# Flamingo block: gated cross-attention, routed refinement and expert feed-forward stages

A Trainium2 kernel in raw Bass, and a series of changes to it. Each change is traced through the code, then its result is given.

The kernel gives each engine its own instruction stream over 2048 tokens, handled as four chunks of 512 or eight batches of 256, and orders the streams with counted semaphores. A projection loop normalises x into xn, transposes it and forms q, k and v. Then q and k are split into three bf16 parts, which SP sends through DRAM into the stacked operands qs and ks. In the attention loop PE computes scores by query for batch b + 1, from which DVE takes maxima, while it computes scores by key for batch b, which ACT exponentiates and `weigh_values` multiplies by v_aug into `o[0]` and `o[1]`. DVE normalises these into attnT and adds the projected result to x. Later stages follow the same pattern for a routed refinement, a second attention and an expert feed-forward layer, with Pool computing the rstd values and weight splits.

## The inputs

The reference program's inputs, by name, type and shape:

~~~text
x: float32 [8, 256, 128]
ctx_1024: float32 [8, 256, 128]
g_xattn: float32 [2]
g_ffn: float32 [2]
L0_xattn_Wq: float32 [128, 128]
L0_xattn_bq: float32 [128]
L0_xattn_Wk: float32 [128, 128]
L0_xattn_bk: float32 [128]
L0_xattn_Wv: float32 [128, 128]
L0_xattn_bv: float32 [128]
L0_xattn_Wo: float32 [128, 128]
L0_xattn_bo: float32 [128]
L0_ffn_integration_weight: float32 [128]
L0_ffn_mu: float32 [128]
L0_ffn_router_w1: float32 [128, 32]
L0_ffn_router_b1: float32 [32]
L0_ffn_router_w2: float32 [32, 8]
L0_ffn_router_b2: float32 [8]
L0_ffn_halt_w1: float32 [128, 32]
L0_ffn_halt_b1: float32 [32]
L0_ffn_halt_w2: float32 [32, 1]
L0_ffn_halt_b2: float32 [1]
L0_ffn_expert_w1: float32 [8, 256, 64]
L0_ffn_expert_b1: float32 [8, 64]
L0_ffn_expert_w2: float32 [8, 64, 384]
L0_ffn_expert_b2: float32 [8, 384]
L0_ffn_shared_w1: float32 [256, 64]
L0_ffn_shared_b1: float32 [64]
L0_ffn_shared_w2: float32 [64, 384]
L0_ffn_shared_b2: float32 [384]
L0_ffn_shared_weight: float32 []
L0_ffn_refine_w1: float32 [128, 256]
L0_ffn_refine_b1: float32 [256]
L0_ffn_refine_w2: float32 [256, 128]
L0_ffn_refine_b2: float32 [128]
L1_ffn_Wr: float32 [128, 8]
L1_ffn_br: float32 [8]
L1_ffn_W1: float32 [8, 128, 512]
L1_ffn_b1: float32 [8, 512]
L1_ffn_W2: float32 [8, 128, 512]
L1_ffn_b2: float32 [8, 512]
L1_ffn_W3: float32 [8, 512, 128]
L1_ffn_b3: float32 [8, 128]
~~~

## The kernel

This version passes the check below. Parts that the changes do not touch are left out, as marked.

~~~python
from contextlib import ExitStack
import concourse.bass as bass
from concourse import mybir
F32 = mybir.dt.float32
F32R = mybir.dt.float32r
BF16 = mybir.dt.bfloat16
U32 = mybir.dt.uint32
U16 = mybir.dt.uint16
F8 = mybir.dt.float8e4
ALU = mybir.AluOpType
ACT = mybir.ActivationFunctionType
AX = mybir.AxisListType
B, S, D = 8, 256, 128
T = B * S
P = 128
NT = T // P
CH = 512
NC = T // CH
TC = CH // P
BC = CH // S
H, HD = 16, 8
PAIRS = H // 2
GROUPS = H // 4
ROWS = 6 * HD
EPS = 1e-5
E = 8
HID = 64
DT = 0.1
FF = 512
MT = FF // P
ONE_BF16 = 0x3F80
CAP = 40.0
class Chain:
    def __init__(self, engine, semaphore):
        self.engine, self.semaphore, self.n = engine, semaphore, 0
    def then(self, instruction):
        instruction.then_inc(self.semaphore, 1)
        self.n += 1
    def wait(self):
        self.engine.wait_ge(self.semaphore, self.n)
def flamingo(nc, a, out):
    ctx = ExitStack()
    with ctx:
        def sb(name, shape, dt=F32):
            return ctx.enter_context(nc.sbuf_tensor(name, shape, dt))
        def sem(name):
            return ctx.enter_context(nc.semaphore(name))
# ... lines 48 to 85 left out
        def sa(name, shape, dt=F32):
            return stage_a.enter_context(nc.sbuf_tensor(name, shape, dt))
# ... lines 88 to 104 left out
        max_rest = sa("max_rest", [P, PAIRS, 2, 2])
        max_parts = sa("max_parts", [P, 2, PAIRS, 2, 3], BF16)
        sumsT = sa("sumsT", [P, CH // 32, 32])
        recip = sa("recip", [P, CH // 32])
        recips = sa("recips", [P, 2, S])
        attnT = sa("attnT", [P, BC, GROUPS, S])
        def parts_view(memory):
            return memory[:, 0:3 * CH].bitcast(BF16).rearrange("p (s r n) -> p s r n", s=2, r=3)
        parts_of = [parts[:], parts_view(attnT[:].rearrange("p b g q -> p (b g q)")),
                    parts_view(probs[:, 1].rearrange("p h k q -> p (h k q)")), parts[:]]
        stage_a.close()
        stage_b = ExitStack()
        def sm(name, shape, dt=F32):
            return stage_b.enter_context(nc.sbuf_tensor(name, shape, dt))
        hidden = sm("hidden", [P, 2, 4, NC, CH])
        hidden_end = nc.sbuf_base
# ... lines 121 to 146 left out
        def sc(name, shape, dt=F32):
            return stage_c.enter_context(nc.sbuf_tensor(name, shape, dt))
# ... lines 149 to 178 left out
        stacked = nc.dram_tensor("stacked", [2, D, 6, T], BF16).ap()
        bank = [ctx.enter_context(nc.psum_tensor(f"bank{i}", [P, CH], F32)) for i in range(8)]
# ... lines 181 to 191 left out
        xb_ready = sem("xb_ready")
        xn_ready = sem("xn_ready")
        xT_psum = sem("xT_psum")
        xT_ready = sem("xT_ready")
        qkv_psum = sem("qkv_psum")
        qk_high = sem("qk_high")
        qk_used = sem("qk_used")
        v_ready = sem("v_ready")
        parts_ready = sem("parts_ready")
        stacked_out = [sem(f"stacked_out{c}") for c in range(NC)]
        stacks_in = [sem(f"stacks_in{c}") for c in range(NC)]
        ks_zero = sem("ks_zero")
        v_aug_ready = sem("v_aug_ready")
# ... lines 205 to 278 left out
        N_CONSTS = 9
        N_WEIGHTS = 23
        block = ctx.enter_context(nc.Block())
        def chunk(c):
            return slice(c * CH, (c + 1) * CH)
        def gate_use(it, c):
            return (4 + 3 * it) * c + 4 * NC * it
        @block.sync
        def _(sp):
            xv = a["x"].rearrange("(t p) f -> p t f", p=P)
            sp.dma_start(x[:, 0:TC, :], xv[:, 0:TC, :]).then_inc(x_in[0], 16)
            for dst, src in ((ident, a["ident"]), (wqT, a["wqT"]), (wkT, a["wkT"]), (wvT, a["wvT"])):
                sp.dma_start(dst[:], src).then_inc(consts_in, 16)
            sp.dma_start(ctxT[:], a["ctxT"]).then_inc(ctx_in, 16)
            for c in range(1, NC):
                sp.dma_start(x[:, c * TC:(c + 1) * TC, :], xv[:, c * TC:(c + 1) * TC, :]).then_inc(x_in[c], 16)
            for dst, src in ((rw1, "rw1"), (rw2, "rw2"), (rb1, "rb1"), (ew1, "ew1"), (eb1, "eb1"), (ew2, "ew2"), (eb2, "eb2"),
                             (choice_rows, "choice_rows"), (sw1, "sw1"), (sb1, "sb1"), (sw2, "sw2"), (sb2, "sb2"), (hw2, "hw2"),
                             (mu, "mu"), (iota24, "iota24"), (fw1, "fw1"), (fb1, "fb1"), (fw2, "fw2")):
                sp.dma_start(dst[:], a[src]).then_inc(weights_in, 16)
            for dst, src in ((rb2, "rb2"), (hb2, "hb2"), (iw, "iw"), (fb2, "fb2")):
                sp.dma_start(dst[:], a[src].partition_broadcast(P)).then_inc(weights_in, 16)
            sp.dma_start(shared_w[:, 0:1], a["shared_w"].partition_broadcast(P)).then_inc(weights_in, 16)
            for c in range(NC):
                sp.wait_ge(parts_ready, c + 1)
                pc = parts_of[c]
                for s, r0, r1, lo in ((0, 0, 3, 0), (0, 3, 4, 2), (0, 4, 6, 1)):
                    sp.dma_start(stacked[s, :, r0:r1, chunk(c)], pc[:, s, lo:lo + r1 - r0, :]).then_inc(stacked_out[c], 16)
                for r0, r1, part in ((0, 3, 2), (3, 5, 1), (5, 6, 0)):
                    sp.dma_start(stacked[1, :, r0:r1, chunk(c)],
                                 pc[:, 1, part:part + 1, :].to_broadcast([P, r1 - r0, CH])).then_inc(stacked_out[c], 16)
                sp.wait_ge(stacked_out[c], 96)
                sp.wait_ge(ks_zero, c + 1)
                for h in range(2):
                    rows = slice(ROWS * h, ROWS * h + ROWS)
                    view = stacked.rearrange("s (p a d) r n -> s a (d r) p n", a=2, d=HD)
                    sp.dma_start(qs[rows, :, chunk(c)], view[0, h, :, :, chunk(c)]).then_inc(stacks_in[c], 16)
                    sp.dma_start(ks[rows, :, h, chunk(c)], view[1, h, :, :, chunk(c)]).then_inc(stacks_in[c], 16)
                    sp.dma_start(ks[96:102, :, h, chunk(c)].bitcast(U16), a["max_rows"][h].rearrange("r (p n) -> r p n", p=PAIRS)).then_inc(stacks_in[c], 16)
            sp.wait_ge(x1_ready, B)
            sp.dma_start(choice_sel.bitcast(U16), a["choice_sel"]).then_inc(selectors_in, 16)
            sp.dma_start(weight_sel, a["weight_sel"]).then_inc(selectors_in, 16)
# ... lines 321 to 325 left out
            for dst, src in ((wr, a["wr"]), (br, a["br"].partition_broadcast(P)), (b12, a["b12"]), (b3, a["b3"]), (iota8, a["iota8"])):
                sp.dma_start(dst[:], src).then_inc(small2_in, 16)
            for e in range(E):
                if e >= 2:
                    sp.wait_ge(down_psum, NC * (e - 1))
                    sp.wait_ge(w12_ready, e - 1)
                sp.dma_start(w12[:, e % 2, 0, :], a["w1"][e]).then_inc(w_in[e], 16)
                sp.dma_start(w12[:, e % 2, 1, :], a["w2"][e]).then_inc(w_in[e], 16)
# ... lines 334 to 340 left out
        def _(pool):
# ... lines 342 to 346 left out
            def rstd_of(norm):
                for c in range(NC):
                    pool.wait_ge(stats_ready, NC * norm + c + 1)
                    r = rstd[:, c * TC:(c + 1) * TC]
                    steps.then(nc.gpsimd.tensor_scalar(r, meanvar[:, c * TC:(c + 1) * TC, 1], EPS, None, ALU.add))
                    steps.wait()
                    nc.gpsimd.tensor_tensor(r, r, minus_half[:, 0:TC], ALU.pow).then_inc(rstd_ready, 1)
            rstd_of(0)
            pool.wait_ge(bo_gated, 1)
            for c in range(NC):
                pool.wait_ge(xn_ready, c + 1)
                xc = x[:, c * TC:(c + 1) * TC, :]
                nc.gpsimd.tensor_tensor(xc, xc, bo[:].rearrange("p (o f) -> p o f", o=1).to_broadcast([P, TC, D]), ALU.add).then_inc(xb_ready, 1)
            for b in range(B):
                if b % BC == 0:
                    pool.wait_ge(v_ready, b // BC + 1)
                if b >= BC:
                    pool.wait_ge(pv_done, GROUPS * (b - BC + 1))
                nc.gpsimd.tensor_copy(v_aug[:, b % BC, :, :, 0:HD], v_all[:, 2 * b:2 * b + 2, :, :]).then_inc(v_aug_ready, 1)
            pool.wait_ge(weights_in, 16 * N_WEIGHTS)
            for i in range(3):
# ... lines 368 to 380 left out
                    steps.then(nc.gpsimd.tensor_tensor(eb2[:], eb2[:], part, ALU.subtract))
                    steps.wait()
            pool.sem_inc(eb2_ready, 1)
            for i in range(2):
                nc.gpsimd.tensor_tensor(fw2[:, i, :], fw2[:, i, :], iw[:], ALU.mult)
            nc.gpsimd.tensor_tensor(fb2[:], fb2[:], iw[:], ALU.mult).then_inc(fb2_ready, 1)
            rstd_of(1)
            pool.wait_ge(x1_ready, B)
            nc.gpsimd.memset(route, 0.0).then_inc(route_zero, 1)
            for c in range(NC):
                pool.wait_ge(xn_ready, NC + c + 1)
                pool.wait_ge(xT_psum, NC + c + 1)
                pool.wait_ge(fb2_ready, 1)
                xc = xn[:, c * TC:(c + 1) * TC, :]
                steps.then(nc.gpsimd.tensor_tensor(xc, xc, fb2[:].rearrange("p (o f) -> p o f", o=1).to_broadcast([P, TC, D]), ALU.add))
            pool.wait_ge(chosen_ready, 16)
# ... lines 397 to 404 left out
            def split_weights(e):
                pool.wait_ge(w_in[e], 48)
                if e >= 2:
                    pool.wait_ge(up_psum, NC * MT * (e - 1))
                steps.then(nc.gpsimd.tensor_copy(w12_hi[:, e % 2, :, :], w12[:, e % 2, :, :]))
                steps.wait()
                nc.gpsimd.tensor_tensor(w12_lo[:, e % 2, :, :], w12[:, e % 2, :, :], w12_hi[:, e % 2, :, :].bitcast(F32),
                                        ALU.subtract).then_inc(w12_ready, 1)
            pool.wait_ge(x2_ready, NC)
            split_weights(0)
            rstd_of(3)
            for c in range(NC):
                pool.wait_ge(xT_ready, 3 * NC + c + 1)
                pool.wait_ge(xT_hi_ready, c + 1)
                nc.gpsimd.tensor_tensor(xT_lo[:, chunk(c)], xT[:, chunk(c)], xT_hi[:, chunk(c)].bitcast(F32), ALU.subtract).then_inc(xT_lo_ready, 1)
            for e in range(1, E):
                split_weights(e)
        @block.scalar
        def _(act):
            for dst, src in ((qk_bias, a["qk_bias"]), (gates, a["gates"]), (bv, a["bv"].partition_broadcast(P)),
                             (bo, a["bo"].partition_broadcast(P)), (wo, a["wo"])):
                act.dma_start(dst[:], src).then_inc(consts_in, 16)
            act.wait_ge(consts_in, 16 * N_CONSTS)
            nc.scalar.activation(tg[:], gates[:], ACT.Tanh).then_inc(tg_ready, 1)
            for c in range(NC):
                act.wait_ge(xT_psum, c + 1)
                nc.scalar.copy(xT[:, chunk(c)], bank[4 * (c % 2)][:]).then_inc(xT_ready, 1)
                act.wait_ge(qkv_psum, c + 1)
                if c == 3:
                    act.wait_ge(stacked_out[0], 96)
                for s in range(2):
                    if c >= 1:
                        act.wait_ge(qk_used, 2 * (c - 1) + s + 1)
                    ps = bank[4 * (c % 2) + 1 + s]
                    nc.scalar.activation(qk[:, s, :], ps[:], ACT.Identity, bias=qk_bias[:, s:s + 1]).then_inc(qk_high, 1)
                    nc.scalar.activation(parts_of[c][:, s, 2, :], ps[:], ACT.Identity, bias=qk_bias[:, s:s + 1]).then_inc(qk_high, 1)
            for b in range(B):
                for h in range(H):
                    if h < 2:
                        act.wait_ge(maxT_psum, 2 * b + h + 1)
                        src = bank[s1[h][0]][:].bitcast(BF16)[96:102, :].rearrange("r (p n) -> r p n", n=S)
                        nc.scalar.copy(qs[96:102, 4 * h:4 * h + 4, b * S:(b + 1) * S], src).then_inc(maxT_ready, 1)
                    g = GROUPS * b + h // 4
                    act.wait_ge(s2_ready, H * b + h + 1)
                    if h == 4 and b == 0:
                        act.wait_ge(stacked_out[2], 96)
                    if h % 4 == 0 and g >= 2:
                        act.wait_ge(pv_done, g - 1)
                    nc.scalar.activation(probs[:, g % 2, h % 4, :, :], s2[h % 2][:].rearrange("p (k q) -> p k q", k=2), ACT.Exp,
                                         scale=float(HD) ** -0.5).then_inc(exp_done, 1)
            act.wait_ge(weights_in, 16 * N_WEIGHTS)
            for c in range(NC):
                act.wait_ge(xT_psum, NC + c + 1)
                nc.scalar.copy(xT[:, chunk(c)], bank[c][:]).then_inc(xT_ready, 1)
                act.wait_ge(router_psum, c + 1)
                nc.scalar.activation(router_h[:, c, :], bank[4 + c % 2][0:32, :], ACT.Gelu, bias=rb1[:, 0:1]).then_inc(router_h_ready, 1)
            nc.scalar.activation(shared_w[:, 1:2], shared_w[:, 0:1], ACT.Exp, scale=-1.0)
            act.wait_ge(gap_ready, 1)
            nc.scalar.activation(w_first, gap, ACT.Exp).then_inc(exp_gap_ready, 1)
            for c in range(NC):
                act.wait_ge(routeT32_ready, c + 1)
                nc.scalar.copy(routeT[:, c, :], routeT32[:, c, :]).then_inc(routeT_ready, 1)
            for n in range(0, 8 * NC, 2):
                k, j, c = n % 8 // 4, n % 4, n // 8
                act.wait_ge(chosen_psum, n + 1)
                nc.scalar.activation(chosen[:, k, j, c, :], bank[4 + n % 4][:], ACT.Copy, saturate=False).then_inc(chosen_ready, 1)
            for n in range(2 * NC):
                act.wait_ge(weight_psum, n + 1)
                nc.scalar.copy(weight[:, n % 2, n // 2, :], bank[n % 4][:]).then_inc(weight_ready, 1)
            steps = Chain(act, act_step)
            def gelus(it, c):
# ... lines 476 to 485 left out
            def softplus(it, c):
                for k in range(3):
                    u = 3 * (NC * it + c) + k
                    act.wait_ge(capped_ready, u + 1)
                    t = soft[:, k, c % 2, :]
                    steps.then(nc.scalar.activation(t, t, ACT.Exp))
                    steps.wait()
                    nc.scalar.activation(t, t, ACT.Ln, bias=1.0).then_inc(ln_done, 1)
# ... lines 494 to 546 left out
            for n in range(E * NC * MT):
                e, m = n // (NC * MT), n % MT
                act.wait_ge(up_psum, n + 1)
                if n >= 2:
                    act.wait_ge(gated_ready, n - 1)
                nc.scalar.activation(silu_g[:, n % 2, :], bank[2 * (n % 2)][:], ACT.Silu, bias=b12[:, 0, e, m:m + 1]).then_inc(silu_done, 1)
        @block.vector
        def _(dve):
            steps = Chain(dve, dve_step)
            def layer_norm_stats(c):
                for t in range(c * TC, (c + 1) * TC):
                    steps.then(nc.vector.bn_stats(stats[:, t, :], x[:, t, :]))
                steps.wait()
                for t in range(c * TC, (c + 1) * TC):
                    last = nc.vector.bn_aggr(meanvar[:, t, :], stats[:, t, :])
                last.then_inc(stats_ready, 1)
            def layer_norm_apply(c, n):
                dve.wait_ge(rstd_ready, n)
                for t in range(c * TC, (c + 1) * TC):
                    last = nc.vector.tensor_scalar(xn[:, t, :], x[:, t, :], meanvar[:, t, 0:1], rstd[:, t:t + 1],
                                                   ALU.subtract, ALU.mult)
                last.then_inc(xn_ready, 1)
# ... lines 569 to 577 left out
            for c in range(NC):
                dve.wait_ge(qkv_psum, c + 1)
                vb = bank[4 * (c % 2) + 3][:].rearrange("p (t f) -> p t f", f=D)
                nc.vector.tensor_tensor(v_all[:, c * TC:(c + 1) * TC].rearrange("p t h d -> p t (h d)"), vb,
                                        bv[:].rearrange("p (o f) -> p o f", o=1).to_broadcast([P, TC, D]), ALU.add).then_inc(v_ready, 1)
                for s in range(2):
                    pc = parts_of[c][:, s]
                    dve.wait_ge(qk_high, 4 * c + 2 * s + 2)
                    nc.vector.tensor_tensor(rest[:, s, :], qk[:, s, :], pc[:, 2, :], ALU.subtract).then_inc(qk_used, 1)
                    dve.wait_ge(qk_used, 2 * c + s + 1)
                    steps.then(nc.vector.tensor_copy(pc[:, 1, :], rest[:, s, :]))
                    steps.wait()
                    last = nc.vector.tensor_tensor(pc[:, 0, :], rest[:, s, :], pc[:, 1, :], ALU.subtract)
                    if s == 0:
                        steps.then(last)
                last.then_inc(parts_ready, 1)
            def maxima(b, p):
                n = PAIRS * b + p
                dve.wait_ge(s1_ready, n + 1)
                i, j = s1[n % 2]
                for h, bk in enumerate((i, j)):
                    last = nc.vector.tensor_reduce(negmax[:, p, h, :], bank[bk][:].rearrange("p (q k) -> p q k", q=2), AX.X, ALU.max, negate=True)
                last.then_inc(max_done, 1)
            def split_maxima(b):
                dve.wait_ge(max_done, PAIRS * (b + 1))
                if b:
                    dve.wait_ge(maxT_psum, 2 * b)
                hi, mid, lo = (max_parts[:, :, :, :, i].rearrange("p q r h -> p r h q") for i in range(3))
                steps.then(nc.vector.tensor_copy(hi, negmax[:]))
                steps.wait()
                steps.then(nc.vector.tensor_tensor(max_rest[:], negmax[:], hi, ALU.subtract))
                steps.wait()
                steps.then(nc.vector.tensor_copy(mid, max_rest[:]))
                steps.wait()
                nc.vector.tensor_tensor(lo, max_rest[:], mid, ALU.subtract).then_inc(max_parts_ready, 1)
            def normalise(b, half):
                n = 2 * b + half
                dve.wait_ge(pv_done, GROUPS * b + 2 * half + 2)
                if b >= 2 and half == 0:
                    dve.wait_ge(y_psum, b - 1)
                if n == 0:
                    dve.wait_ge(stacked_out[1], 96)
                if n:
                    dve.wait_ge(attn_ready, n)
                steps.then(nc.vector.transpose(sumsT[:].rearrange("p i r -> p (i r)"), o[half][:]))
                steps.wait()
                steps.then(nc.vector.reciprocal(recip[:], sumsT[:, :, HD]))
                steps.wait()
                steps.then(nc.vector.transpose(recips[:].rearrange("p a q -> p (a q)"), recip[:].rearrange("p (i o) -> p i o", o=1).to_broadcast([P, CH // 32, 32])))
                steps.wait()
                nc.vector.tensor_tensor(attnT[:, b % BC, 2 * half:2 * half + 2, :], o[half][:].rearrange("p (a q) -> p a q", a=2),
                                        recips[:], ALU.mult).then_inc(attn_ready, 1)
            def residual(b):
                dve.wait_ge(y_psum, b + 1)
                if b % BC == 0:
                    dve.wait_ge(xb_ready, b // BC + 1)
                xb = x[:, 2 * b:2 * b + 2, :].rearrange("p t f -> p (t f)")
                nc.vector.scalar_tensor_tensor(xb, s2[0][:, 0:2 * D], tg[:, 0:1], xb, ALU.mult, ALU.add).then_inc(x1_ready, 1)
            for p in range(PAIRS):
                maxima(0, p)
            split_maxima(0)
            for b in range(B):
                for p in range(PAIRS):
                    if p == 3 and b > 0:
                        residual(b - 1)
                    if p == 5 and b > 0 and b % BC == 0:
                        dve.wait_ge(x1_ready, b)
                        layer_norm_stats(b // BC - 1)
                    if b + 1 < B:
                        maxima(b + 1, p)
                if b + 1 < B:
                    split_maxima(b + 1)
                normalise(b, 0)
                normalise(b, 1)
            residual(B - 1)
            dve.wait_ge(x1_ready, B)
            layer_norm_stats(NC - 1)
            for c in range(NC):
                layer_norm_apply(c, NC + c + 1)
            dve.wait_ge(logits_psum, 1)
            dve.wait_ge(weights_in, 16 * N_WEIGHTS)
            steps.then(nc.vector.tensor_tensor(logits, bank[6][:, 0:NT * E].rearrange("p (t e) -> p t e", e=E),
                                               rb2[:].rearrange("p (o e) -> p o e", o=1).to_broadcast([P, NT, E]), ALU.add))
            steps.wait()
            for t in range(NT):
                steps.then(nc.vector.max(top[:, t, :], logits[:, t, :]))
            steps.wait()
            for t in range(NT):
                steps.then(nc.vector.max_index(top_at[:, t, :], top[:, t, :], logits[:, t, :]))
            nc.vector.tensor_tensor(gap, top[:, :, 1], top[:, :, 0], ALU.subtract).then_inc(gap_ready, 1)
            steps.wait()
            steps.then(nc.vector.tensor_copy(top_atf, top_at[:, :, 0:2]))
# ... lines 670 to 695 left out
            def mask_first(it, c):
                for j in range(4):
                    e = 4 * (NC * it + c) + j
                    dve.wait_ge(gelu_done, 5 * (NC * it + c) + j + 1)
                    nc.vector.tensor_tensor(hidden[:, 0, j, c, :], unmasked[:, e % 2, :], chosen[:, 0, j, c, :], ALU.mult).then_inc(masked_first, 1)
            def softplus(it, c):
                def capped(k):
                    u = 3 * (NC * it + c) + k
                    dve.wait_ge(soft_psum, u + 1)
                    nc.vector.tensor_scalar(soft[:, k, c % 2, :], bank[2 + u % 3][:], sb2[:, 1:2] if k == 0 else 0.0, CAP,
                                            ALU.add, ALU.min).then_inc(capped_ready, 1)
                def uncapped(k):
                    u = 3 * (NC * it + c) + k
                    dve.wait_ge(ln_done, u + 1)
                    t = soft[:, k, c % 2, :]
                    nc.vector.scalar_tensor_tensor(t, bank[2 + u % 3][:], sb2[:, 1:2] if k == 0 else 0.0, t, ALU.add, ALU.max).then_inc(soft_done, 1)
# ... lines 712 to 717 left out
            def scale_first(c):
                s = [soft[:, k, c % 2, :] for k in range(3)]
                dve.wait_ge(soft_done, 3 * c + 3)
                steps.then(nc.vector.tensor_scalar(s[0], s[0], shared_w[:, 2:3], None, ALU.mult))
                steps.then(nc.vector.tensor_tensor(s[1], s[1], weight[:, 0, c, :], ALU.mult))
                steps.then(nc.vector.tensor_tensor(s[2], s[2], weight[:, 1, c, :], ALU.mult))
# ... lines 724 to 747 left out
            def scale_second(c):
                dve.wait_ge(soft_done, 3 * (NC + c) + 3)
                for k in range(3):
                    sk = soft[:, k, c % 2, :]
                    steps.then(nc.vector.scalar_tensor_tensor(sk, xT[:, chunk(c)], mu[:, 0:1], sk, ALU.subtract, ALU.mult))
            def second_step(c):
# ... lines 754 to 775 left out
                steps.wait()
                nc.vector.tensor_tensor(xc, xc, t[0], ALU.add).then_inc(state_ready, 1)
            for it in range(2):
                for c in range(NC):
# ... lines 780 to 786 left out
            for c in range(NC):
                xc = x[:, c * TC:(c + 1) * TC, :].rearrange("p t f -> p (t f)")
                base = xn[:, c * TC:(c + 1) * TC, :].rearrange("p t f -> p (t f)")
                steps.then(nc.vector.scalar_tensor_tensor(xc, base, tg[:, 2:3], xc, ALU.mult, ALU.add))
                steps.wait()
                dve.wait_ge(refined_psum, c + 1)
                nc.vector.scalar_tensor_tensor(xc, bank[2 + c % 2][:], tg[:, 2:3], xc, ALU.mult, ALU.add).then_inc(x2_ready, 1)
                dve.wait_ge(x2_ready, c + 1)
                layer_norm_stats(c)
            for c in range(NC):
                layer_norm_apply(c, 2 * NC + c + 1)
            def fuse(b):
                dve.wait_ge(exp2_done, b + 1)
                steps.then(nc.vector.reciprocal(sums2[:, b, :], sums2[:, b, :]))
                steps.wait()
                steps.then(nc.vector.tensor_scalar(sums2[:, b, :], sums2[:, b, :], tg[:, 1:2], None, ALU.mult))
                steps.wait()
                dve.wait_ge(fused_psum, b + 1)
                for q in range(2):
                    xt = x[:, 2 * b + q, :]
                    last = nc.vector.scalar_tensor_tensor(xt, bank[4 + b % 2][:, q * D:(q + 1) * D], sums2[:, b, q:q + 1], xt, ALU.mult, ALU.add)
                last.then_inc(x3_ready, 1)
            for b in range(B + 2):
                if b < B:
                    dve.wait_ge(scores_psum, b + 1)
                    nc.vector.tensor_reduce(negmax2[:, b, :], bank[b % 2][:].rearrange("p (q k) -> p q k", q=2), AX.X, ALU.max,
                                            negate=True).then_inc(negmax2_ready, 1)
                if b > 1:
                    fuse(b - 2)
                    if b % BC == 1:
                        dve.wait_ge(x3_ready, b - 1)
                        layer_norm_stats(b // BC - 1)
            for c in range(NC):
                layer_norm_apply(c, 3 * NC + c + 1)
            dve.wait_ge(small2_in, 16 * 5)
            dve.wait_ge(logits2_psum, 1)
            steps.then(nc.vector.tensor_tensor(logits2[:], bank[6][:, 0:NT * E].rearrange("p (t e) -> p t e", e=E),
                                               br[:].rearrange("p (o e) -> p o e", o=1).to_broadcast([P, NT, E]), ALU.add))
            steps.wait()
            for t in range(NT):
                steps.then(nc.vector.max(top2[:, t, :], logits2[:, t, :]))
            steps.wait()
            for t in range(NT):
                steps.then(nc.vector.max_index(top2_at[:, t, :], top2[:, t, :], logits2[:, t, :]))
            nc.vector.tensor_tensor(gap2[:], top2[:, :, 1], top2[:, :, 0], ALU.subtract).then_inc(gap2_ready, 1)
            steps.wait()
            steps.then(nc.vector.tensor_copy(top2_atf[:], top2_at[:, :, 0:2]))
# ... lines 834 to 857 left out
            def add_expert(k):
                e, c = k // NC, k % NC
                dve.wait_ge(down_psum, k + 1)
                if k >= NC:
                    dve.wait_ge(added, k - NC + 1)
                for t in range(TC):
                    xt = x[:, c * TC + t, :]
                    last = nc.vector.scalar_tensor_tensor(xt, bank[4 + k % 2][:, t * D:(t + 1) * D], share[:, c * TC + t, e:e + 1], xt,
                                                          ALU.mult, ALU.add)
                last.then_inc(added, 1)
# ... lines 868 to 878 left out
        def _(pe):
            pe.wait_ge(consts_in, 16 * N_CONSTS)
            for c in range(NC):
                bk = [bank[4 * (c % 2) + i] for i in range(4)]
                pe.wait_ge(xn_ready, c + 1)
                if c >= 2:
                    pe.wait_ge(qk_high, 4 * (c - 1))
                    pe.wait_ge(v_ready, c - 1)
                for t in range(TC):
                    last = nc.tensor.transpose(bk[0][:, t * P:(t + 1) * P], xn[:, c * TC + t, :], ident[:])
                last.then_inc(xT_psum, 1)
                if c == 0:
                    pe.wait_ge(ctx_in, 16)
# ... lines 892 to 895 left out
                pe.wait_ge(xT_ready, c + 1)
                nc.tensor.matmul(bk[1][:], wqT[:], xT[:, chunk(c)], start=True, stop=True).then_inc(qkv_psum, 1)
            def scores_by_query(b, p):
                n = PAIRS * b + p
                if n >= 2:
                    pe.wait_ge(max_done, n - 1)
                for h in range(2):
                    for q in range(2):
                        last = nc.tensor.matmul(bank[s1[n % 2][h]][:, q * S:(q + 1) * S],
                                                qs[0:96, p, b * S + q * P:b * S + (q + 1) * P],
                                                ks[0:96, p, h, b * S:(b + 1) * S], start=True, stop=True)
                last.then_inc(s1_ready, 1)
            def transpose_maxima(b, half):
                if half == 0:
                    pe.wait_ge(max_parts_ready, b + 1)
                dst = bank[s1[half][0]][:].bitcast(BF16)
                for i in range(4):
                    for q in range(2):
                        last = nc.tensor.transpose(dst[96:102, i * S + q * P:i * S + (q + 1) * P],
                                                   max_parts[:, q, 4 * half + i, :, :].rearrange("p h r -> p (h r)"), identb[:])
                last.then_inc(maxT_psum, 1)
            def scores_by_key(b, h):
                n = H * b + h
                if n >= 2:
                    pe.wait_ge(exp_done, n - 1)
                for k in range(2):
                    last = nc.tensor.matmul(s2[h % 2][:, k * S:(k + 1) * S],
                                            ks[0:102, h // 2, h % 2, b * S + k * P:b * S + (k + 1) * P],
                                            qs[0:102, h // 2, b * S:(b + 1) * S], start=True, stop=True)
                last.then_inc(s2_ready, 1)
            def weigh_values(b, g):
                pe.wait_ge(exp_done, H * b + 4 * g + 4)
                if g % 2 == 0 and b:
                    pe.wait_ge(attn_ready, 2 * (b - 1) + g // 2 + 1)
                for k in range(2):
                    for j in range(4):
                        last = nc.tensor.matmul(o[g // 2][32 * j:32 * j + 32, (g % 2) * S:(g % 2 + 1) * S],
                                                v_aug[:, b % BC, k, 4 * g + j, :], probs[:, g % 2, j, k, :],
                                                start=(k == 0), stop=(k == 1), skip_group_check=True)
                last.then_inc(pv_done, 1)
            def project(b):
                pe.wait_ge(attn_ready, 2 * b + 2)
                for q in range(2):
                    for g in range(GROUPS):
                        last = nc.tensor.matmul(s2[0][:, q * D:(q + 1) * D], attnT[:, b % BC, g, q * P:(q + 1) * P], wo[:, g, :],
                                                start=(g == 0), stop=(g == GROUPS - 1))
                last.then_inc(y_psum, 1)
            pe.wait_ge(qk_high, 4 * NC)
            pe.wait_ge(v_ready, NC)
            pe.wait_ge(stacks_in[0], 96)
            for p in range(PAIRS):
                scores_by_query(0, p)
            for b in range(B):
                transpose_maxima(b, 0)
                transpose_maxima(b, 1)
                if b:
                    weigh_values(b - 1, GROUPS - 1)
                if (b + 1) % BC == 0 and b + 1 < B:
                    pe.wait_ge(stacks_in[(b + 1) // BC], 96)
                pe.wait_ge(v_aug_ready, b + 1)
                for h in range(H):
                    if h in (0, 3, H // 2):
                        pe.wait_ge(maxT_ready, 2 * b + 1 + (h > 0))
                    if h == 6 and b > 0:
                        pe.wait_ge(exp_done, H * b + 5)
                        project(b - 1)
                        pe.wait_ge(x1_ready, b)
                    scores_by_key(b, h)
                    if h % 2 == 1 and b + 1 < B:
                        scores_by_query(b + 1, h // 2)
                    if h % 4 == 1 and h > 4:
                        weigh_values(b, h // 4 - 1)
            weigh_values(B - 1, GROUPS - 1)
            project(B - 1)
            pe.wait_ge(weights_in, 16 * N_WEIGHTS)
            pe.wait_ge(x1_ready, B)
            pe.wait_ge(selectors_in, 32)
            def transpose_tiles(c, src, count, norm):
                pe.wait_ge(xn_ready, NC * norm + c + 1)
                for t in range(TC):
                    last = nc.tensor.transpose(bank[c][:, t * P:(t + 1) * P], src[:, c * TC + t, :], ident[:])
                last.then_inc(count, 1)
            for c in range(NC):
                transpose_tiles(c, xn, xT_psum, 1)
            for c in range(NC):
                pe.wait_ge(xT_ready, NC + c + 1)
                if c >= 2:
                    pe.wait_ge(router_h_ready, c - 1)
                nc.tensor.matmul(bank[4 + c % 2][0:32, :], rw1[:], xT[:, chunk(c)], start=True, stop=True).then_inc(router_psum, 1)
            for c in range(NC):
                pe.wait_ge(router_h_ready, c + 1)
# ... lines 987 to 1029 left out
            def controller(dst, k, part, c):
                cols = slice(part * D, (part + 1) * D)
                if k == 0:
                    return nc.tensor.matmul(dst, sw2[:, cols], shared_h[:, c, :], start=True, stop=True)
                nc.tensor.matmul(dst, eb2_rows[:, k - 1, cols], routeT[:, c, :], start=True, stop=False)
                for j in range(4):
                    last = nc.tensor.matmul(dst, ew2[:, j, cols], hidden[:, k - 1, j, c, :], start=False, stop=(j == 3))
                return last
# ... lines 1038 to 1083 left out
            def transpose_chunk(c, norm, first):
                pe.wait_ge(xn_ready, NC * norm + c + 1)
                for t in range(TC):
                    last = nc.tensor.transpose(bank[first + c][:, t * P:(t + 1) * P], xn[:, c * TC + t, :], ident[:])
                last.then_inc(xT_psum, 1)
# ... lines 1089 to 1096 left out
            for b in range(B + 2):
# ... lines 1098 to 1114 left out
                if b > 1:
                    d = b - 2
                    pe.wait_ge(probsT_ready, d + 1)
                    if d >= 2:
                        pe.wait_ge(x3_ready, d - 1)
                    for q in range(2):
                        for k in range(2):
# ... lines 1122 to 1128 left out
            for c in range(NC):
                pe.wait_ge(xT_ready, 3 * NC + c + 1)
                for t in range(TC):
                    n = c * TC + t
                    last = nc.tensor.matmul(bank[6][:, n * E:(n + 1) * E], xT[:, n * P:(n + 1) * P], wr[:], start=True, stop=True)
            last.then_inc(logits2_psum, 1)
            def up(n):
                e, k, m = n // (NC * MT), n // MT, n % MT
                if n % (NC * MT) == 0:
                    pe.wait_ge(w12_ready, e + 1)
                if n < NC * MT and m == 0:
                    pe.wait_ge(xT_hi_ready, NC)
                    pe.wait_ge(xT_lo_ready, k + 1)
                if n >= 2:
                    pe.wait_ge(gated_ready, n - 1)
                cols, xc = slice(m * P, (m + 1) * P), chunk(k % NC)
                for i in range(2):
                    dst, w_hi, w_lo = bank[2 * (n % 2) + i][:], w12_hi[:, e % 2, i, cols], w12_lo[:, e % 2, i, cols]
                    nc.tensor.matmul(dst, w_hi, xT_hi[:, xc], start=True, stop=False)
                    nc.tensor.matmul(dst, w_hi, xT_lo[:, xc], start=False, stop=False)
                    last = nc.tensor.matmul(dst, w_lo, xT_hi[:, xc], start=False, stop=True)
                last.then_inc(up_psum, 1)
            up(0)
            up(1)
            pe.wait_ge(share_ready, 1)
            for c in range(NC):
                if c >= 2:
                    pe.wait_ge(shareT_ready, c - 1)
                for t in range(TC):
                    last = nc.tensor.transpose(bank[4 + c % 2][0:E, t * P:(t + 1) * P], share[:, c * TC + t, :], ident[:])
# ... lines 1159 to 1166 left out
            pe.wait_ge(shareT_ready, NC)
            def down(k):
                e, c = k // NC, k % NC
                pe.wait_ge(gated_ready, MT * (k + 1))
                if k >= 2:
                    pe.wait_ge(added, k - 1)
                for t in range(TC):
                    for m in range(MT):
                        last = nc.tensor.matmul(bank[4 + k % 2][:, t * D:(t + 1) * D], gated[:, k % 2, m, t * P:(t + 1) * P],
                                                w3[:, e % 2, m, :], start=(m == 0), stop=(m == MT - 1))
                last.then_inc(down_psum, 1)
            for n in range(2, E * NC * MT):
                up(n)
                if n % MT == 1 and n > MT:
                    down(n // MT - 1)
            down(E * NC - 1)
def lay_out(i, np):
    x = i["x"].reshape(T, D)
    context = i["ctx_1024"].reshape(T, D)
    wo = np.zeros((4, 32, GROUPS, D), np.float32)
    wo[:, :HD] = i["L0_xattn_Wo"].reshape(D, GROUPS, 4, HD).transpose(2, 3, 1, 0)
    rows = np.zeros((2, 6, PAIRS * CH), np.uint16)
    rows[0, 0:3] = ONE_BF16
    rows[1, 3:6] = ONE_BF16
    f = {k[len("L0_ffn_"):]: v for k, v in i.items() if k.startswith("L0_ffn_")}
    choice_rows = np.zeros((P, 6), np.float32)
    choice_sel = np.zeros((P, 2, 4, P), np.uint16)
    weight_sel = np.zeros((P, 2, P), np.float32)
    eb2 = np.zeros((P, 3 * D), np.float32)
    for k in range(2):
        for r in range(3):
            choice_rows[32 * k + E * r:32 * k + E * r + E, 3 * k + r] = 1
            eb2[32 * k + E * r:32 * k + E * r + E] = f["expert_b2"]
        for e in range(E):
            choice_sel[32 * k + e, k, e // 2, HID * (e % 2):HID * (e % 2) + HID] = ONE_BF16
        weight_sel[64 + 32 * k, k] = 1
    sw1 = np.zeros((P, 2, 96), np.float32)
    sw1[:, :, :HID] = f["shared_w1"].reshape(2, P, HID).transpose(1, 0, 2)
    sw1[:, 0, HID:] = f["halt_w1"]
    sw2 = np.zeros((96, 3 * D), np.float32)
    sw2[:HID] = f["shared_w2"]
    hw2 = np.zeros((96, P), np.float32)
    hw2[HID:] = f["halt_w2"]
    return {
        "rw1": f["router_w1"], "rw2": f["router_w2"], "rb1": f["router_b1"][:, None], "rb2": f["router_b2"],
        "ew1": f["expert_w1"].transpose(1, 0, 2).reshape(2, P, E * HID).transpose(1, 0, 2),
        "eb1": f["expert_b1"].reshape(4, P).T, "ew2": f["expert_w2"].reshape(4, P, 3 * D).transpose(1, 0, 2),
        "eb2": eb2, "choice_rows": choice_rows, "choice_sel": choice_sel, "weight_sel": weight_sel,
        "sw1": sw1, "sb1": np.concatenate([f["shared_b1"], f["halt_b1"]])[:, None], "sw2": sw2,
        "sb2": f["shared_b2"].reshape(3, P).T, "hw2": hw2, "hb2": f["halt_b2"], "mu": f["mu"][:, None],
        "shared_w": f["shared_weight"].reshape(1), "iota24": np.broadcast_to(np.tile(np.arange(E, dtype=np.float32), 3), (P, 24)),
        "fw1": f["refine_w1"], "fb1": f["refine_b1"].reshape(2, P).T, "fw2": f["refine_w2"].reshape(2, P, D).transpose(1, 0, 2),
        "w1": i["L1_ffn_W1"], "w2": i["L1_ffn_W2"], "w3": i["L1_ffn_W3"].reshape(E, MT, P, D).transpose(0, 2, 1, 3),
        "b12": np.stack([i["L1_ffn_b1"], i["L1_ffn_b2"]]).reshape(2, E, MT, P).transpose(3, 0, 1, 2),
        "b3": i["L1_ffn_b3"], "wr": i["L1_ffn_Wr"], "br": i["L1_ffn_br"],
        "iota8": np.broadcast_to(np.arange(E, dtype=np.float32), (P, E)),
        "iw": f["integration_weight"], "fb2": f["refine_b2"],
        "x": x, "ctx": context, "ctxT": context.T, "ident": np.eye(P, dtype=np.float32),
        "wqT": i["L0_xattn_Wq"].T, "wkT": i["L0_xattn_Wk"].T, "wvT": i["L0_xattn_Wv"].T,
        "wo": wo.reshape(P, GROUPS, D), "max_rows": rows,
        "qk_bias": np.stack([i["L0_xattn_bq"], i["L0_xattn_bk"]], 1),
        "bv": i["L0_xattn_bv"], "bo": i["L0_xattn_bo"],
        "gates": np.broadcast_to(np.concatenate([i["g_xattn"], i["g_ffn"]]), (P, 4)),
    }
_OUTS = [((8, 256, 128), 'float32')]
def kernel(**inputs):
# ... lines 1233 to 1242 left out
    for name, v in arrays.items():
        v = c(v)
        feed[f"in_{name}_dram"] = v
        a[name] = nc.dram_tensor(f"in_{name}_dram", v.shape, _mybir.dt.from_np(v.dtype), kind="ExternalInput").ap()
    out = nc.dram_tensor("out_0_dram", (T, D), F32, kind="ExternalOutput").ap()
# ... lines 1248 to 1251 left out
~~~

## The check

Each version is built for the chip and then run in the instruction-level simulator with its race detector on. The run must end, and the outputs must be finite and agree with the reference within bounds. A version can fail by a data race (a PSUM bank conflict among them), a semaphore race, a deadlock, NaN or inf, wrong values, a read of memory that it has not written, or a refusal by the build. The simulator fills memory that was never written with NaN and refuses most reads of bytes that still belong to an earlier tile.

## Change 1, to the kernel above

~~~diff
--- before.py
+++ after.py
@@ -640,9 +640,12 @@
                 for p in range(PAIRS):
                     if p == 3 and b > 0:
                         residual(b - 1)
-                    if p == 5 and b > 0 and b % BC == 0:
-                        dve.wait_ge(x1_ready, b)
-                        layer_norm_stats(b // BC - 1)
+                    if b > 1 and b % BC == 1:
+                        if p == 1:
+                            dve.wait_ge(x1_ready, b - 1)
+                            layer_norm_stats(b // BC - 1)
+                        if p == 4:
+                            layer_norm_apply(b // BC - 1, NC + b // BC)
                     if b + 1 < B:
                         maxima(b + 1, p)
                 if b + 1 < B:
@@ -652,8 +655,7 @@
             residual(B - 1)
             dve.wait_ge(x1_ready, B)
             layer_norm_stats(NC - 1)
-            for c in range(NC):
-                layer_norm_apply(c, NC + c + 1)
+            layer_norm_apply(NC - 1, 2 * NC)
             dve.wait_ge(logits_psum, 1)
             dve.wait_ge(weights_in, 16 * N_WEIGHTS)
             steps.then(nc.vector.tensor_tensor(logits, bank[6][:, 0:NT * E].rearrange("p (t e) -> p t e", e=E),
@@ -793,8 +795,9 @@
                 nc.vector.scalar_tensor_tensor(xc, bank[2 + c % 2][:], tg[:, 2:3], xc, ALU.mult, ALU.add).then_inc(x2_ready, 1)
                 dve.wait_ge(x2_ready, c + 1)
                 layer_norm_stats(c)
-            for c in range(NC):
-                layer_norm_apply(c, 2 * NC + c + 1)
+                if c:
+                    layer_norm_apply(c - 1, 2 * NC + c)
+            layer_norm_apply(NC - 1, 3 * NC)
             def fuse(b):
                 dve.wait_ge(exp2_done, b + 1)
                 steps.then(nc.vector.reciprocal(sums2[:, b, :], sums2[:, b, :]))
@@ -816,8 +819,10 @@
                     if b % BC == 1:
                         dve.wait_ge(x3_ready, b - 1)
                         layer_norm_stats(b // BC - 1)
-            for c in range(NC):
-                layer_norm_apply(c, 3 * NC + c + 1)
+                    if b % BC == 0 and b > BC:
+                        dve.wait_ge(xT_psum, 3 * NC)
+                        layer_norm_apply(b // BC - 2, 3 * NC + b // BC - 1)
+            layer_norm_apply(NC - 1, 4 * NC)
             dve.wait_ge(small2_in, 16 * 5)
             dve.wait_ge(logits2_psum, 1)
             steps.then(nc.vector.tensor_tensor(logits2[:], bank[6][:, 0:NT * E].rearrange("p (t e) -> p t e", e=E),
~~~

The change moves several layer_norm_apply calls from separate loops into the attention, refinement and fuse loops, so that each chunk of xn is normalised earlier. Two things are to be checked: whether Pool, which runs rstd_of(1) after all its v_aug copies, can raise rstd_ready to NC + 1 while DVE waits inside batch b = 3, and whether each earlier write of xn follows the last read of that chunk.

`rstd_of(0)` leaves `rstd_ready` at 4. The fifth increment belongs to `rstd_of(1)`, which Pool reaches only after eight v_aug copies; the copy for b = 5 waits for `pv_done` 16 and the one for b = 7 for 24. In DVE's batch 3, `layer_norm_apply(0, 5)` stands at p == 4 ahead of `maxima(4, 4)`, so `max_done` is then 36.

At h = 13 of batch 3 PE issues `scores_by_query(4, 6)`, where n = 38 needs `max_done` 37. PE stops there, before `weigh_values(3, 2)`. Batches 0 to 2 gave 12 counts of `pv_done`, and `weigh_values(3, 0)` and `(3, 1)` two more: 14. Pool's copy for b = 5 needs 16, so `rstd_of(1)` never starts, `rstd_ready` stays at 4, and DVE never issues `maxima(4, 4)`. The circle is closed.

The xn writes are ordered: DVE has passed `qkv_psum`, which follows PE's first transposes; each refinement read of `base` is followed by `steps.wait()`; the fuse loop waits for `xT_psum` 12. Nothing there releases the three engines.

Verdict: it deadlocks.

Result: the version deadlocked.

~~~text
DeadlockException: Deadlock detected!
simulate(): machine quiescent with 29 timeline(s) still parked — deadlock:
  core 0 I-145: parked on SemWait { wait: SyncWait { sync_type: semaphore, id: 140, ant_name: Some("x1_ready"), wait_mode: sem_ge_imm, wait_value: Some(8), wait_reg: None }, receive_overhead_ns: 0 }
  core 0 I-2067: parked on SemWait { wait: SyncWait { sync_type: semaphore, id: 108, ant_name: Some("rstd_ready"), wait_mode: sem_ge_imm, wait_value: Some(5), wait_reg: None }, receive_overhead_ns: 7 }
  core 0 I-2068: parked on DeviceAcquire { device: Engine { engine: DVE, component: WAIT_STAGE }, role: OTHER, parts: DeviceParts { mask: 65535, mode: 0 } }
  core 0 I-2069: parked on DeviceAcquire { device: Engine { engine: DVE, component: WAIT_STAGE }, role: OTHER, parts: DeviceParts { mask: 65535, mode: 0 } }
[cut]
~~~

## Change 2, to the kernel above

This one passes the check and is taken as given; some later changes start from it.

~~~diff
--- before.py
+++ after.py
@@ -384,9 +384,9 @@
             for i in range(2):
                 nc.gpsimd.tensor_tensor(fw2[:, i, :], fw2[:, i, :], iw[:], ALU.mult)
             nc.gpsimd.tensor_tensor(fb2[:], fb2[:], iw[:], ALU.mult).then_inc(fb2_ready, 1)
-            rstd_of(1)
             pool.wait_ge(x1_ready, B)
             nc.gpsimd.memset(route, 0.0).then_inc(route_zero, 1)
+            rstd_of(1)
             for c in range(NC):
                 pool.wait_ge(xn_ready, NC + c + 1)
                 pool.wait_ge(xT_psum, NC + c + 1)
@@ -640,9 +640,6 @@
                 for p in range(PAIRS):
                     if p == 3 and b > 0:
                         residual(b - 1)
-                    if p == 5 and b > 0 and b % BC == 0:
-                        dve.wait_ge(x1_ready, b)
-                        layer_norm_stats(b // BC - 1)
                     if b + 1 < B:
                         maxima(b + 1, p)
                 if b + 1 < B:
@@ -650,8 +647,9 @@
                 normalise(b, 0)
                 normalise(b, 1)
             residual(B - 1)
-            dve.wait_ge(x1_ready, B)
-            layer_norm_stats(NC - 1)
+            for c in range(NC):
+                dve.wait_ge(x1_ready, BC * (c + 1))
+                layer_norm_stats(c)
             for c in range(NC):
                 layer_norm_apply(c, NC + c + 1)
             dve.wait_ge(logits_psum, 1)
@@ -791,6 +789,7 @@
                 steps.wait()
                 dve.wait_ge(refined_psum, c + 1)
                 nc.vector.scalar_tensor_tensor(xc, bank[2 + c % 2][:], tg[:, 2:3], xc, ALU.mult, ALU.add).then_inc(x2_ready, 1)
+            for c in range(NC):
                 dve.wait_ge(x2_ready, c + 1)
                 layer_norm_stats(c)
             for c in range(NC):
@@ -806,16 +805,16 @@
                     xt = x[:, 2 * b + q, :]
                     last = nc.vector.scalar_tensor_tensor(xt, bank[4 + b % 2][:, q * D:(q + 1) * D], sums2[:, b, q:q + 1], xt, ALU.mult, ALU.add)
                 last.then_inc(x3_ready, 1)
-            for b in range(B + 2):
+            for b in range(B + 1):
                 if b < B:
                     dve.wait_ge(scores_psum, b + 1)
                     nc.vector.tensor_reduce(negmax2[:, b, :], bank[b % 2][:].rearrange("p (q k) -> p q k", q=2), AX.X, ALU.max,
                                             negate=True).then_inc(negmax2_ready, 1)
-                if b > 1:
-                    fuse(b - 2)
-                    if b % BC == 1:
-                        dve.wait_ge(x3_ready, b - 1)
-                        layer_norm_stats(b // BC - 1)
+                if b > 0:
+                    fuse(b - 1)
+            for c in range(NC):
+                dve.wait_ge(x3_ready, BC * (c + 1))
+                layer_norm_stats(c)
             for c in range(NC):
                 layer_norm_apply(c, 3 * NC + c + 1)
             dve.wait_ge(small2_in, 16 * 5)
@@ -1132,24 +1131,6 @@
                     n = c * TC + t
                     last = nc.tensor.matmul(bank[6][:, n * E:(n + 1) * E], xT[:, n * P:(n + 1) * P], wr[:], start=True, stop=True)
             last.then_inc(logits2_psum, 1)
-            def up(n):
-                e, k, m = n // (NC * MT), n // MT, n % MT
-                if n % (NC * MT) == 0:
-                    pe.wait_ge(w12_ready, e + 1)
-                if n < NC * MT and m == 0:
-                    pe.wait_ge(xT_hi_ready, NC)
-                    pe.wait_ge(xT_lo_ready, k + 1)
-                if n >= 2:
-                    pe.wait_ge(gated_ready, n - 1)
-                cols, xc = slice(m * P, (m + 1) * P), chunk(k % NC)
-                for i in range(2):
-                    dst, w_hi, w_lo = bank[2 * (n % 2) + i][:], w12_hi[:, e % 2, i, cols], w12_lo[:, e % 2, i, cols]
-                    nc.tensor.matmul(dst, w_hi, xT_hi[:, xc], start=True, stop=False)
-                    nc.tensor.matmul(dst, w_hi, xT_lo[:, xc], start=False, stop=False)
-                    last = nc.tensor.matmul(dst, w_lo, xT_hi[:, xc], start=False, stop=True)
-                last.then_inc(up_psum, 1)
-            up(0)
-            up(1)
             pe.wait_ge(share_ready, 1)
             for c in range(NC):
                 if c >= 2:
@@ -1175,10 +1156,24 @@
                         last = nc.tensor.matmul(bank[4 + k % 2][:, t * D:(t + 1) * D], gated[:, k % 2, m, t * P:(t + 1) * P],
                                                 w3[:, e % 2, m, :], start=(m == 0), stop=(m == MT - 1))
                 last.then_inc(down_psum, 1)
-            for n in range(2, E * NC * MT):
-                up(n)
-                if n % MT == 1 and n > MT:
-                    down(n // MT - 1)
+            for n in range(E * NC * MT):
+                e, k, m = n // (NC * MT), n // MT, n % MT
+                if n % (NC * MT) == 0:
+                    pe.wait_ge(w12_ready, e + 1)
+                if n < NC * MT and m == 0:
+                    pe.wait_ge(xT_hi_ready, NC)
+                    pe.wait_ge(xT_lo_ready, k + 1)
+                if n >= 2:
+                    pe.wait_ge(gated_ready, n - 1)
+                cols, xc = slice(m * P, (m + 1) * P), chunk(k % NC)
+                for i in range(2):
+                    up, w_hi, w_lo = bank[2 * (n % 2) + i][:], w12_hi[:, e % 2, i, cols], w12_lo[:, e % 2, i, cols]
+                    nc.tensor.matmul(up, w_hi, xT_hi[:, xc], start=True, stop=False)
+                    nc.tensor.matmul(up, w_hi, xT_lo[:, xc], start=False, stop=False)
+                    last = nc.tensor.matmul(up, w_lo, xT_hi[:, xc], start=False, stop=True)
+                last.then_inc(up_psum, 1)
+                if m == 1 and k > 0:
+                    down(k - 1)
             down(E * NC - 1)
 def lay_out(i, np):
     x = i["x"].reshape(T, D)
~~~

## Change 3, on top of change 2

~~~diff
--- before.py
+++ after.py
@@ -108,10 +108,6 @@
         recip = sa("recip", [P, CH // 32])
         recips = sa("recips", [P, 2, S])
         attnT = sa("attnT", [P, BC, GROUPS, S])
-        def parts_view(memory):
-            return memory[:, 0:3 * CH].bitcast(BF16).rearrange("p (s r n) -> p s r n", s=2, r=3)
-        parts_of = [parts[:], parts_view(attnT[:].rearrange("p b g q -> p (b g q)")),
-                    parts_view(probs[:, 1].rearrange("p h k q -> p (h k q)")), parts[:]]
         stage_a.close()
         stage_b = ExitStack()
         def sm(name, shape, dt=F32):
@@ -195,7 +191,6 @@
         xT_ready = sem("xT_ready")
         qkv_psum = sem("qkv_psum")
         qk_high = sem("qk_high")
-        qk_used = sem("qk_used")
         v_ready = sem("v_ready")
         parts_ready = sem("parts_ready")
         stacked_out = [sem(f"stacked_out{c}") for c in range(NC)]
@@ -301,7 +296,7 @@
             sp.dma_start(shared_w[:, 0:1], a["shared_w"].partition_broadcast(P)).then_inc(weights_in, 16)
             for c in range(NC):
                 sp.wait_ge(parts_ready, c + 1)
-                pc = parts_of[c]
+                pc = parts
                 for s, r0, r1, lo in ((0, 0, 3, 0), (0, 3, 4, 2), (0, 4, 6, 1)):
                     sp.dma_start(stacked[s, :, r0:r1, chunk(c)], pc[:, s, lo:lo + r1 - r0, :]).then_inc(stacked_out[c], 16)
                 for r0, r1, part in ((0, 3, 2), (3, 5, 1), (5, 6, 0)):
@@ -430,14 +425,13 @@
                 act.wait_ge(xT_psum, c + 1)
                 nc.scalar.copy(xT[:, chunk(c)], bank[4 * (c % 2)][:]).then_inc(xT_ready, 1)
                 act.wait_ge(qkv_psum, c + 1)
-                if c == 3:
-                    act.wait_ge(stacked_out[0], 96)
+                if c >= 1:
+                    act.wait_ge(parts_ready, c)
+                    act.wait_ge(stacked_out[c - 1], 96)
                 for s in range(2):
-                    if c >= 1:
-                        act.wait_ge(qk_used, 2 * (c - 1) + s + 1)
                     ps = bank[4 * (c % 2) + 1 + s]
                     nc.scalar.activation(qk[:, s, :], ps[:], ACT.Identity, bias=qk_bias[:, s:s + 1]).then_inc(qk_high, 1)
-                    nc.scalar.activation(parts_of[c][:, s, 2, :], ps[:], ACT.Identity, bias=qk_bias[:, s:s + 1]).then_inc(qk_high, 1)
+                    nc.scalar.activation(parts[:, s, 2, :], ps[:], ACT.Identity, bias=qk_bias[:, s:s + 1]).then_inc(qk_high, 1)
             for b in range(B):
                 for h in range(H):
                     if h < 2:
@@ -446,8 +440,6 @@
                         nc.scalar.copy(qs[96:102, 4 * h:4 * h + 4, b * S:(b + 1) * S], src).then_inc(maxT_ready, 1)
                     g = GROUPS * b + h // 4
                     act.wait_ge(s2_ready, H * b + h + 1)
-                    if h == 4 and b == 0:
-                        act.wait_ge(stacked_out[2], 96)
                     if h % 4 == 0 and g >= 2:
                         act.wait_ge(pv_done, g - 1)
                     nc.scalar.activation(probs[:, g % 2, h % 4, :, :], s2[h % 2][:].rearrange("p (k q) -> p k q", k=2), ACT.Exp,
@@ -581,10 +573,10 @@
                 nc.vector.tensor_tensor(v_all[:, c * TC:(c + 1) * TC].rearrange("p t h d -> p t (h d)"), vb,
                                         bv[:].rearrange("p (o f) -> p o f", o=1).to_broadcast([P, TC, D]), ALU.add).then_inc(v_ready, 1)
                 for s in range(2):
-                    pc = parts_of[c][:, s]
+                    pc = parts[:, s]
                     dve.wait_ge(qk_high, 4 * c + 2 * s + 2)
-                    nc.vector.tensor_tensor(rest[:, s, :], qk[:, s, :], pc[:, 2, :], ALU.subtract).then_inc(qk_used, 1)
-                    dve.wait_ge(qk_used, 2 * c + s + 1)
+                    steps.then(nc.vector.tensor_tensor(rest[:, s, :], qk[:, s, :], pc[:, 2, :], ALU.subtract))
+                    steps.wait()
                     steps.then(nc.vector.tensor_copy(pc[:, 1, :], rest[:, s, :]))
                     steps.wait()
                     last = nc.vector.tensor_tensor(pc[:, 0, :], rest[:, s, :], pc[:, 1, :], ALU.subtract)
@@ -615,8 +607,6 @@
                 dve.wait_ge(pv_done, GROUPS * b + 2 * half + 2)
                 if b >= 2 and half == 0:
                     dve.wait_ge(y_psum, b - 1)
-                if n == 0:
-                    dve.wait_ge(stacked_out[1], 96)
                 if n:
                     dve.wait_ge(attn_ready, n)
                 steps.then(nc.vector.transpose(sumsT[:].rearrange("p i r -> p (i r)"), o[half][:]))
@@ -638,7 +628,7 @@
             split_maxima(0)
             for b in range(B):
                 for p in range(PAIRS):
-                    if p == 3 and b > 0:
+                    if p == 2 and b > 0:
                         residual(b - 1)
                     if b + 1 < B:
                         maxima(b + 1, p)
~~~

The change uses the single buffer parts for all chunks, replaces the qk_used handshake with waits on parts_ready and stacked_out, and calls residual at p == 2. Two things are to be checked: whether DVE and the DMAs have finished with qk and parts before ACT writes the next chunk, and whether PE can reach project(b - 1) without maxima(b + 1, 2), which now follows residual(b - 1).

Six DMAs per chunk read `parts`, each adding 16 to `stacked_out[c]`, so 96 is the full count. For c >= 1 ACT waits for `parts_ready` c and `stacked_out[c - 1]` 96 before it writes qk or parts. On DVE the subtraction that reads `qk[:, s, :]`, the copy into part 1 and the last subtraction of s == 0 all join `steps`, and `steps.wait()` stands before the final subtraction of s == 1, which raises `parts_ready`. Its count therefore covers every use of the chunk on DVE. DVE's next writes into parts wait for `qk_high`, which ACT raises behind those same two waits. No chunk uses attnT or probs as its parts any more, so the waits removed before the exponentials and in `normalise` have no reader left to protect.

At p == 2 of batch b < 7, DVE has issued `maxima(b + 1, 0)` and `(b + 1, 1)`, so `max_done` reaches 8(b + 1) + 2. Before `project(b - 1)` PE issues `scores_by_query(b + 1, 2)` at h = 5, which needs only 8(b + 1) + 1. `project` needs `attn_ready` 2b, raised in DVE's previous iteration, and the exponential of h = 4, which needs `pv_done` 4b from the head of PE's iteration. Batch 7 has no such scores. `y_psum` thus reaches b, `residual` runs, and `x1_ready` releases PE.

Verdict: it passes the check.

Result: the version passed the check.

## Change 4, on top of change 2

~~~diff
--- before.py
+++ after.py
@@ -615,8 +615,6 @@
                 dve.wait_ge(pv_done, GROUPS * b + 2 * half + 2)
                 if b >= 2 and half == 0:
                     dve.wait_ge(y_psum, b - 1)
-                if n == 0:
-                    dve.wait_ge(stacked_out[1], 96)
                 if n:
                     dve.wait_ge(attn_ready, n)
                 steps.then(nc.vector.transpose(sumsT[:].rearrange("p i r -> p (i r)"), o[half][:]))
~~~

The change removes DVE's wait on stacked_out[1] before the first normalise call. Two things are to be checked: whether the DMAs that read parts_of[1], a view of attnT, have completed before normalise(0, 0) writes attnT, and whether the waits behind pv_done for b = 0, which pass through stacks_in[0], also cover those DMAs.

`parts_of[1]` views the first 3 * CH = 1536 fp32 columns of attnT, and `normalise(0, 0)` writes columns 0 to 511. Apart from DVE itself, the readers are SP's six DMAs for c = 1, which bring `stacked_out[1]` to 96. SP executes `sp.wait_ge(stacked_out[c], 96)` for c = 1 before it issues any DMA of c = 2. The Trainium skill's page "DMA: Bandwidth & Descriptors" states that the full increment means the data has landed, so the reads of chunk 1 have ended when chunk 2 starts.

`stacks_in[0]` alone proves only chunk 0, because PE waits for `stacks_in[1]` in batch 1. The cover comes through ACT. `normalise(0, 0)` waits for `pv_done` 2, which needs `weigh_values(0, 1)`; that call waits for `exp_done` 8, so the exponentials of h = 4 to 7 must be complete. Ahead of h = 4 in batch 0 ACT executes `act.wait_ge(stacked_out[2], 96)`.

The chain is `stacked_out[1]`, SP's issue of chunk 2, `stacked_out[2]`, `exp_done`, `pv_done`, DVE. The write to attnT follows the reads with the removed wait gone.

Verdict: it passes the check.

Result: the version passed the check.

## Change 5, on top of change 3

~~~diff
--- before.py
+++ after.py
@@ -433,11 +433,11 @@
                     nc.scalar.activation(qk[:, s, :], ps[:], ACT.Identity, bias=qk_bias[:, s:s + 1]).then_inc(qk_high, 1)
                     nc.scalar.activation(parts[:, s, 2, :], ps[:], ACT.Identity, bias=qk_bias[:, s:s + 1]).then_inc(qk_high, 1)
             for b in range(B):
+                for half in range(2):
+                    act.wait_ge(maxT_psum, 2 * b + half + 1)
+                    src = o[half][:].bitcast(BF16)[96:102, :].rearrange("r (p n) -> r p n", n=S)
+                    nc.scalar.copy(qs[96:102, 4 * half:4 * half + 4, b * S:(b + 1) * S], src).then_inc(maxT_ready, 1)
                 for h in range(H):
-                    if h < 2:
-                        act.wait_ge(maxT_psum, 2 * b + h + 1)
-                        src = bank[s1[h][0]][:].bitcast(BF16)[96:102, :].rearrange("r (p n) -> r p n", n=S)
-                        nc.scalar.copy(qs[96:102, 4 * h:4 * h + 4, b * S:(b + 1) * S], src).then_inc(maxT_ready, 1)
                     g = GROUPS * b + h // 4
                     act.wait_ge(s2_ready, H * b + h + 1)
                     if h % 4 == 0 and g >= 2:
@@ -632,9 +632,10 @@
                         residual(b - 1)
                     if b + 1 < B:
                         maxima(b + 1, p)
+                    if p == 6:
+                        normalise(b, 0)
                 if b + 1 < B:
                     split_maxima(b + 1)
-                normalise(b, 0)
                 normalise(b, 1)
             residual(B - 1)
             for c in range(NC):
@@ -800,13 +801,15 @@
                     dve.wait_ge(scores_psum, b + 1)
                     nc.vector.tensor_reduce(negmax2[:, b, :], bank[b % 2][:].rearrange("p (q k) -> p q k", q=2), AX.X, ALU.max,
                                             negate=True).then_inc(negmax2_ready, 1)
-                if b > 0:
-                    fuse(b - 1)
-            for c in range(NC):
-                dve.wait_ge(x3_ready, BC * (c + 1))
-                layer_norm_stats(c)
-            for c in range(NC):
-                layer_norm_apply(c, 3 * NC + c + 1)
+                if b > 1:
+                    fuse(b - 2)
+                    if b % BC == 1:
+                        dve.wait_ge(x3_ready, b - 1)
+                        layer_norm_stats(b // BC - 1)
+                    if b % BC == 0 and b > BC:
+                        dve.wait_ge(xT_psum, 3 * NC)
+                        layer_norm_apply(b // BC - 2, 3 * NC + b // BC - 1)
+            layer_norm_apply(NC - 1, 4 * NC)
             dve.wait_ge(small2_in, 16 * 5)
             dve.wait_ge(logits2_psum, 1)
             steps.then(nc.vector.tensor_tensor(logits2[:], bank[6][:, 0:NT * E].rearrange("p (t e) -> p t e", e=E),
@@ -914,8 +917,8 @@
                 last.then_inc(s2_ready, 1)
             def weigh_values(b, g):
                 pe.wait_ge(exp_done, H * b + 4 * g + 4)
-                if g % 2 == 0 and b:
-                    pe.wait_ge(attn_ready, 2 * (b - 1) + g // 2 + 1)
+                if g % 2 == 0:
+                    pe.wait_ge(maxT_ready, 2 * b + g // 2 + 1)
                 for k in range(2):
                     for j in range(4):
                         last = nc.tensor.matmul(o[g // 2][32 * j:32 * j + 32, (g % 2) * S:(g % 2 + 1) * S],
@@ -937,16 +940,13 @@
             for b in range(B):
                 transpose_maxima(b, 0)
                 transpose_maxima(b, 1)
-                if b:
-                    weigh_values(b - 1, GROUPS - 1)
                 if (b + 1) % BC == 0 and b + 1 < B:
                     pe.wait_ge(stacks_in[(b + 1) // BC], 96)
+                pe.wait_ge(maxT_ready, 2 * b + 2)
                 pe.wait_ge(v_aug_ready, b + 1)
                 for h in range(H):
-                    if h in (0, 3, H // 2):
-                        pe.wait_ge(maxT_ready, 2 * b + 1 + (h > 0))
-                    if h == 6 and b > 0:
-                        pe.wait_ge(exp_done, H * b + 5)
+                    if h == 4 and b > 0:
+                        pe.wait_ge(exp_done, H * b + 3)
                         project(b - 1)
                         pe.wait_ge(x1_ready, b)
                     scores_by_key(b, h)
@@ -954,7 +954,7 @@
                         scores_by_query(b + 1, h // 2)
                     if h % 4 == 1 and h > 4:
                         weigh_values(b, h // 4 - 1)
-            weigh_values(B - 1, GROUPS - 1)
+                weigh_values(b, GROUPS - 1)
             project(B - 1)
             pe.wait_ge(weights_in, 16 * N_WEIGHTS)
             pe.wait_ge(x1_ready, B)
~~~

The change has ACT copy the transposed maxima from o[half], gates weigh_values on maxT_ready, moves normalise(b, 0), project and the last weigh_values earlier, and interleaves layer_norm work with fuse. Two things are to be checked: whether transpose_maxima writes the memory that ACT's copy into qs reads, and whether normalise(b - 1, half) has finished reading o[half] before weigh_values(b, g) overwrites it.

The diff leaves `dst = bank[s1[half][0]][:].bitcast(BF16)` in `transpose_maxima`, while ACT now copies rows 96:102 of `o[half]`. These banks differ, since `scores_by_query` rewrites both s1 pairs while `o[0]` collects `weigh_values`. The eight `bank` tensors fill PSUM, and the projection loop filled all of them with fp32 transposes, q, k and v. In batch 0 ACT waits only for `maxT_psum` 1, and `weigh_values` is held behind `maxT_ready`, so `o[0]` still contains old fp32 words. Of the 6 x 1024 bf16 values read, half are low mantissa halves, and on average one in 256 of these has all exponent bits set. ACT's copy into `qs[96:102]` reads NaN.

Overwriting `o[half]` is ordered: at h == 4 `project(b - 1)` waits for `attn_ready` 2b, and `weigh_values(b, 0)` comes at h == 5.

A second fault lies later. The fuse loop keeps `range(B + 1)`, so `layer_norm_stats` runs at b = 3, 5 and 7 only, `stats_ready` stops at 15, and `layer_norm_apply(NC - 1, 4 * NC)` could never pass. Batch 0 of attention comes first.

Verdict: it produces NaN or inf.

Result: the version produced NaN or inf.

~~~text
NonfiniteError: bank6 has 17 nan elements, 0.27669270833333337%
~~~

## Change 6, on top of change 3

~~~diff
--- before.py
+++ after.py
@@ -628,7 +628,7 @@
             split_maxima(0)
             for b in range(B):
                 for p in range(PAIRS):
-                    if p == 2 and b > 0:
+                    if p == 3 and b > 0:
                         residual(b - 1)
                     if b + 1 < B:
                         maxima(b + 1, p)
@@ -954,7 +954,7 @@
                         scores_by_query(b + 1, h // 2)
                     if h % 4 == 1 and h > 4:
                         weigh_values(b, h // 4 - 1)
-            weigh_values(B - 1, GROUPS - 1)
+                weigh_values(b, GROUPS - 1)
             project(B - 1)
             pe.wait_ge(weights_in, 16 * N_WEIGHTS)
             pe.wait_ge(x1_ready, B)
~~~

The change returns residual to p == 3 and indents the final weigh_values call so that PE issues weigh_values(b, GROUPS - 1) at the end of every batch iteration. Two things are to be checked: whether pv_done rises by exactly GROUPS per batch, as the waits on DVE, ACT and Pool assume, and whether no matmul writes o[1] while normalise(b, 1) reads it.

In batch 0 PE issues `weigh_values(0, 0)`, `(0, 1)` and `(0, 2)` at h = 5, 9 and 13, and now `(0, 3)` at the end: `pv_done` is 4. The line `weigh_values(b - 1, GROUPS - 1)` under `if b:` is still there, so batch 1 issues `(0, 3)` again and raises the count to 5. From then on each iteration adds five, not GROUPS.

Pool's copy for b = 2 waits for `pv_done` 4 and writes `v_aug[:, 0]`, the slot of batch 0. The first `(0, 3)` releases it. The repeated `(0, 3)` reads that slot at heads 12 to 15, yet PE has so far waited only for `v_aug_ready` 1, and the wait for 2 stands after the call. Nothing orders this read against Pool's write, so it may multiply batch 2's values.

The repeat also writes `o[1]`: g = 3 skips the `attn_ready` wait, while `normalise(0, 1)` is released at `pv_done` 4. That conflict is met later, because `normalise(0, 1)` stands behind `normalise(0, 0)` and Pool is free since the end of batch 0. The v_aug read is a data race.

Verdict: it fails with a data race.

Result: the version failed with a data race.

~~~text
RaceCondition: Single-core race (core 0)
READ(v_aug) without proper synchronization with prior op WRITE(v_aug) which is Pool instruction #26, but this READ is only synchronized with Pool instructions through #24.
Prior Instruction I-241 :  PL TensorCopy wait:S[pv_done]>=4 out=[dt.float32@v_aug_set:[[2048, 128], [32, 32], [1, 8]]] in=[dt.float32@xT_set+512:[[2048, 128], [1, 256]]]  update:S[v_aug_ready]++1
Current Instruction I-3876 :  PE Matmult wait:S[exp_done]>=16 out=[dt.float32@bank7_set+256:[[512, 32], [1, 256]]] in=[dt.float32@probs_set+2048:[[4096, 128], [1, 256]], dt.float32@v_aug_set+384:[[2048, 128], [1, 32]]] start_tensor_calc=True stop_tensor_calc=False tile_size=(128, 32) tile_position=(0, 0) 
~~~
